# A change to a kernel

A Trainium2 kernel in raw Bass. Each change is traced through the code before it is run; then its result is given, and at the end why.

## The inputs

From the reference program:

~~~python
kernel_name = 'mk_gnn_preln_d4_gnn_r32_9aa2c1'
~~~

The reference program's inputs, by name, type and shape:

~~~text
x: float32 [3125, 256]
src: int32 [50000]
dst: int32 [50000]
edge_attr_5: float32 [50000, 5]
edge_weight: float32 [50000]
L0_gnn_edge_rep: float32 [6250, 256]
L0_gnn_W1: float32 [512, 256]
L0_gnn_g1: float32 [256]
L0_gnn_b1: float32 [256]
L0_gnn_W2a: float32 [256, 512]
L0_gnn_g2a: float32 [512]
L0_gnn_b2a: float32 [512]
L0_gnn_W2b: float32 [512, 256]
L0_gnn_g2b: float32 [256]
L0_gnn_b2b: float32 [256]
L0_gnn_epsilon: float32 []
L1_gnn_lin0_w: float32 [256, 256]
L1_gnn_lin0_b: float32 [256]
L1_gnn_conv_w: float32 [3, 256, 256]
L2_gnn_weight: float32 [256, 256]
L2_gnn_attn_l: float32 [4, 64]
L2_gnn_attn_r: float32 [4, 64]
L3_gnn_W1: float32 [256, 256]
L3_gnn_b1: float32 [256]
L3_gnn_W2: float32 [256, 256]
L3_gnn_b2: float32 [256]
L3_gnn_wa1: float32 [256]
L3_gnn_ba1: float32 [1]
L3_gnn_wa2: float32 [256]
L3_gnn_ba2: float32 [1]
~~~

## The kernel

This version passes the check below. Parts that the changes do not touch are left out, as marked.

~~~python
from contextlib import ExitStack
import concourse.bass as bass
from concourse import mybir
ALU = mybir.AluOpType
ACT = mybir.ActivationFunctionType
F32 = mybir.dt.float32
F32R = mybir.dt.float32r
BF16 = mybir.dt.bfloat16
F16 = mybir.dt.float16
U8 = mybir.dt.uint8
I32 = mybir.dt.int32
AX_X = mybir.AxisListType.X
P = 128
N = 3125
E = 50000
H = 256
NT = -(-N // P)
NP = NT * P
LAST = N - (NT - 1) * P
BLK = 448
NB = -(-N // BLK)
LD = NB * BLK
JH = H // P
NG = 7
NCH = 392
# ... lines 26 to 36 left out
SPARE = NP * LD
# ... lines 38 to 44 left out
UW = 2 * BLK
RING = 6
ROWS = 4
# ... lines 48 to 95 left out
UNITS = [(pi, *u) for pi in range(5) for u in units_of(pi)]
FIRST = [min(q for q, u in enumerate(UNITS) if u[0] == pi) for pi in range(5)] + [len(UNITS)]
def unit_keys(q):
    pi, gi, _, blocks = UNITS[q]
    return [(groups_of(pi)[gi][0], j, b) for j in range(JH) for b in blocks]
def group_keys(pi, gi):
    return [k for q in range(FIRST[pi], FIRST[pi + 1]) if UNITS[q][1] == gi and UNITS[q][2] == NT - 1 for k in unit_keys(q)]
def group_start(pi, gi):
    return min(q for q in range(FIRST[pi], FIRST[pi + 1]) if UNITS[q][1] == gi)
def psum_plan():
# ... lines 106 to 118 left out
    add("turn", [(0,)], "A")
    for q in range(FIRST[1]):
        if q + 1 < FIRST[1]:
            add("turn", [(q + 1,)], "A")
        if UNITS[q][2] == NT - 1:
            add("agg0", unit_keys(q), "V")
    add("h2", [(j, b) for j in range(2 * JH) for b in range(NB)], "A")
    add("h3", [(j, b) for j in range(JH) for b in range(NB)], "A")
    add("back0", pairs, "V")
    add("gT1", tg, "A")
    add("x0", [(j, b) for j in range(JH) for b in range(NB)], "A")
    add("x0n", pairs, "V")
    add("dinv", [(g,) for g in range(-(-NT // 4))], "V")
# ... lines 132 to 141 left out
    add("xi", [(j, b) for j in range(JH) for b in range(NB)], "A")
    add("a1", [(b,) for b in range(NB)], "A")
# ... lines 144 to 146 left out
def gnn_kernel(nc, x, src, dst, edge_weight, edge_rep, W1, g1, b1, W2a, g2a, b2a, W2b, g2b, b2b,
# ... lines 148 to 150 left out
    number = {(s, k): g for g, (s, k, _) in enumerate(plan)}
# ... lines 152 to 156 left out
    for g, (s, key, _) in enumerate(plan):
        if s in FRONT:
            k = FRONT_BANKS[g % len(FRONT_BANKS)]
        elif s == "turn":
# ... lines 161 to 168 left out
    with ExitStack() as ctx:
# ... lines 170 to 174 left out
        pairs = nc.dram_tensor("pairs", (SPARE + NG * P, 2), F32).ap()
        weights_rows = nc.dram_tensor("weights", (NP, LD), F32).ap()
        tab_p = nc.dram_tensor("tab_p", (NP, H), F32).ap()
# ... lines 178 to 180 left out
        tab_x = nc.dram_tensor("tab_x", (NP, XE), F32).ap()
        tab_l = nc.dram_tensor("tab_l", (NP, HEADS), F32).ap()
        pairs_rows = pairs[0:SPARE].rearrange("(r c) o -> r (c o)", c=LD)
# ... lines 184 to 200 left out
        RA, RB, RC, RD, RE, RF = (k * W_ for k in range(6))
        x_nat = view(RA, NT, H)
        g_nat = view(RB, NT, H)
        gT = view(RC, JH, NP)
        ring_at = -(-nc.sbuf_base // 32) * 32
        ring_t = sb("ring", [P, RING * UW])
        ring_r = nc.alloc_sbuf_tensor_at("ring_r", [P, RING * UW], F32R, offset=ring_at)
        ring = [ring_t[:, k * UW:(k + 1) * UW] for k in range(RING)]
# ... lines 209 to 227 left out
        q_nat, er_nat, erT = view(RD, NT, H), view(RE, NT, H), view(RF, JH, NP)
# ... lines 229 to 236 left out
        lane, slot = view(at, NCH), view(at + NCH, NCH); at += 2 * NCH
# ... lines 238 to 253 left out
        low = [view(at + k * P, P) for k in range(4)]
# ... lines 255 to 259 left out
        uT, h2T, h3T = view(RD, JH, NP), view(RE, 2 * JH, NP), view(RD, JH, NP)
        lhs_at = ((RB, RE), (RB, RC), (RB, RC), (RB, RC), (RB, RE))
        DR = (NB - 1) * BLK
        rows_at = (tuple(RF + DR + k * UW for k in range(ROWS)),) * 4 + (
            (RF + LD, RF + LD + UW, RD + ROWS * UW, RD + (ROWS + 1) * UW),)
        assert DR + ROWS * UW <= W_ and LD + 2 * UW <= W_ and (ROWS + 2) * UW <= W_
        supT, x0T, dinv_row = view(RD, JH, NP), view(RE, JH, NP), view(RF, DR)
        gT2 = view(RF, JH, NP)
        xt_nat, xt_edge = view(RD, NT, XW), view(RD + NT * XW, NT, XE)
        mix = view(RD, NT, H)
        xiT, xj_nat, a1row = view(RD, JH, NP), view(RE, NT, H), view(RF, LD)
        att = [view(RD + k * UW, UW) for k in range(ROWS)]
        att_low = [rounded(f"att_low{k}", RD + k * UW, UW) for k in range(ROWS)]
        assert 16 * P <= DR
        outT = view(RC, JH, NP)
# ... lines 275 to 307 left out
        ident = sb("ident", [P, P])
# ... lines 309 to 327 left out
        dinv = sb("dinv", [P, NT])
# ... lines 329 to 345 left out
        g_loaded, w1_signed, zeroed, conv_loaded = names(
            "g_loaded", "w1_signed", "zeroed", "conv_loaded")
# ... lines 348 to 376 left out
        ring_used, att_sig, att_mul = sem("ring_used"), sem("att_sig"), sem("att_mul")
        rows_high, rows_low = sem("rows_high"), sem("rows_low")
# ... lines 379 to 389 left out
        def nat(d, rows=NP):
# ... lines 391 to 394 left out
            return 0 if g < EARLY else g % 2
        def cells_free(g):
            return NG * (g if g <= EARLY else g - 1 if g > EARLY + 1 else 0)
        def bcast(v, n):
            return v.unsqueeze(2).to_broadcast([v.shape[0], v.shape[1], n])
        def empty_bank(eng, g, also=()):
            eng.wait_ge(filled, g + 1)
            return ps[bank_of[g]]
        def tiles_of(key, per):
            return range(key[-1] * per, min(NT, key[-1] * per + per))
# ... lines 405 to 410 stand in the diff
            pi, _, t, _ = UNITS[q]
            if t == NT - 1:
                eng.wait_ge(filled, number[PASSES[pi], unit_keys(q)[-1]] + 1)
            else:
                eng.wait_ge(ring_used, used_by[q + 1])
        def ring_slot(q):
            if UNITS[q][0] == 4:
                k = (q - FIRST[4]) % (RING // 2)
                return ring_t[:, 2 * k * UW:(2 * k + 2) * UW], pair_full[k], 16 * ((q - FIRST[4]) // (RING // 2) + 1)
            return ring[q % RING], ring_full[q % RING], 16 * (q // RING + 1)
        def counted(q):
            return ring_slot(q)[0][:, 0:2 * unit_width(q)].rearrange("p (c f) -> p c f", f=2)
        pair_no, n_pairs = [], 0
        for _, _, t, _ in UNITS[:FIRST[1]]:
# ... lines 425 to 433 left out
        def lhs_split(pi, part):
            return lhs_r[lhs_at[pi][part]][:, :].rearrange("p (t c) -> p t c", c=H)
        def rows_split(pi, q):
            return rows_r[rows_at[pi][q % ROWS]][:, :]
        def low_part(q):
            if UNITS[q][0] == 0:
                return rows_split(0, q)[:, BLK:UW]
            if UNITS[q][0] == 4:
                return att_low[(q - FIRST[4]) % ROWS][:, :]
            return ring_r[:, q % RING * UW:(q % RING + 1) * UW]
        def lhs_step(pi, s):
            return {0: 0, 2: NSPLIT, 3: NSPLIT + NPAIR, 4: NSPLIT + 2 * NPAIR}[pi] + s + 1
        def high_rows(q):
            pi, _, t, _ = UNITS[q]
            w = unit_width(q)
            slot, full, n = ring_slot(q)
            if pi == 4:
                nc.scalar.wait_ge(att_mul, q - FIRST[4] + 1)
            else:
                nc.scalar.wait_ge(full, n)
            if q >= ROWS:
                wait_unit_used(nc.scalar, q - ROWS)
            high = rows_split(pi, q)[:, 0:w]
            if pi == 0:
                nc.scalar.activation(high, counted(q)[:, :, 0], ACT.Copy).then_inc(rows_high, 1)
            elif pi == 4:
                nc.scalar.activation(high, att[(q - FIRST[4]) % ROWS][:, 0:w], ACT.Copy).then_inc(rows_high, 1)
            else:
                nc.scalar.activation(high, slot[:, 0:w], ACT.Identity,
                                     scale=dinv[:, t:t + 1]).then_inc(rows_high, 1)
        def low_rows(q):
            pi, _, t, _ = UNITS[q]
            w = unit_width(q)
            high, low = rows_split(pi, q)[:, 0:w].bitcast(F32), low_part(q)[:, 0:w]
            nc.vector.wait_ge(rows_high, q + 1)
            if pi == 0:
                nc.vector.tensor_tensor(low, counted(q)[:, :, 0], high, ALU.subtract).then_inc(rows_low, 1)
            elif pi == 4:
                nc.vector.tensor_tensor(low, att[(q - FIRST[4]) % ROWS][:, 0:w], high, ALU.subtract).then_inc(rows_low, 1)
            else:
                nc.vector.scalar_tensor_tensor(low, ring_slot(q)[0][:, 0:w], dinv[:, t:t + 1], high, ALU.mult,
                                               ALU.subtract).then_inc(rows_low, 1)
        def low_pass(pi, skip, drain, beside=lambda u: None):
            groups = range(1, len(groups_of(pi)))
            drains = {group_start(pi, gi) + DRAIN_AT: gi - 1 for gi in groups}
            for q in range(FIRST[pi] + skip, FIRST[pi + 1]):
                if q in drains:
                    drain(drains[q])
                low_rows(q)
                beside(q - FIRST[pi])
            drain(len(groups_of(pi)) - 1)
        block = ctx.enter_context(nc.Block())
        @block.sync
        def _(sp):
            sp.wait_ge(memset_done, 1)
            full = 3 * P * P
            for raw, dram in ((raw_dst, dst), (raw_src, src), (raw_w, edge_weight)):
                sp.dma_start(raw[:, 0:3, :], dram[0:full].rearrange("(b p e) -> p b e", p=P, e=P)).then_inc(raw_ready, 16)
                sp.dma_start(raw[0:ROWS_E - 3 * P, 3, :], dram[full:ROWS_E * P].rearrange("(p e) -> p e", e=P)).then_inc(raw_ready, 16)
                sp.dma_start(raw[ROWS_E - 3 * P:ROWS_E - 3 * P + 1, 3, 0:LAST_E],
                             dram[ROWS_E * P:E].unsqueeze(0)).then_inc(raw_ready, 16)
            sp.dma_start(absg[:, :], g1.unsqueeze(0).to_broadcast([P, H])).then_inc(g_loaded, 16)
            sp.dma_start(nb_row[:, :], b1.unsqueeze(0).to_broadcast([P, H])).then_inc(g_loaded, 16)
            sp.dma_start(epsc[:, 0:1], epsilon.unsqueeze(0).to_broadcast([P, 1])).then_inc(g_loaded, 16)
            sp.dma_start(w1[:, :, :], W1.rearrange("(j p) n -> p j n", p=P)).then_inc(w1_loaded, 16)
            sp.wait_ge(memset_done, 2)
# ... lines 500 to 508 stand in the diff
            sp.dma_start(tab_p[(NT - 1) * P + 48:N], g_nat[48:LAST, NT - 1, :]).then_inc(tables_stored, 16)
            sp.wait_ge(low_copied, 1)
            sp.dma_start(low_rows_d[0:3 * P].rearrange("(b p) e -> p b e", p=P),
                         low_sb[:, 0:3 * P].rearrange("p (b e) -> p b e", e=P)).then_inc(low_stored, 16)
            sp.dma_start(low_rows_d[3 * P:KS], low_sb[4 * P - KS:P, 3 * P:4 * P]).then_inc(low_stored, 16)
            sp.wait_ge(low_stored, 32)
            def load_cells(g):
                sp.wait_ge(same_ready, cells_free(g))
                k, _ = cells_slot(g)
                sp.dma_start(cells_b[k], cells[g * NG:(g + 1) * NG].rearrange("a e -> (a e)").unsqueeze(0).to_broadcast([P, NG * P])).then_inc(r_loaded[k], 16)
# ... lines 519 to 542 left out
                if i >= 3:
                    sp.wait_ge(m_sum, 4 * (i - 2))
                sp.dma_start(zin[i % 3], zbuf[:, 8 * i:8 * i + 8, :]).then_inc(z_loaded[i % 3], 16)
            def load_unit(q):
                pi, _, t, blocks = UNITS[q]
                slot, full, _ = ring_slot(q)
                n, c0 = unit_width(q), blocks[0] * BLK
                if pi == 4:
                    if q < FIRST[4] + RING // 2:
                        wait_unit_used(sp, FIRST[4] - 1)
                    else:
# ... lines 554 to 563 stand in the diff
                    return
                k, c0 = turn_slot(q), t // 2 * 2 * P
                n = min(2 * P, LD - c0)
                sp.wait_ge(drained_a, nth[number["turn", (q,)]])
                sp.dma_start(weights_rows[b * BLK:b * BLK + 3 * P, c0:c0 + n].rearrange("(i p) c -> p i c", p=P),
                             turned[k][:, 0:3, 0:n]).then_inc(turn_stored[k], 16)
                sp.dma_start(weights_rows[b * BLK + 3 * P:(b + 1) * BLK, c0:c0 + n],
                             turned[k][0:BLK - 3 * P, 3, 0:n]).then_inc(turn_stored[k], 16)
            def stream(pi):
                if pi == 1:
                    wait_turned(sp)
                    sp.dma_start(attn[:, 0, :], attn_l.rearrange("h d -> (h d)").unsqueeze(0).to_broadcast([P, H])).then_inc(gat_loaded, 16)
                    sp.dma_start(attn[:, 1, :], attn_r.rearrange("h d -> (h d)").unsqueeze(0).to_broadcast([P, H])).then_inc(gat_loaded, 16)
                    sp.dma_start(conv[:, :, :], conv_w.rearrange("l (j p) n -> p (l j) n", p=P)).then_inc(conv_loaded, 16)
                for q in range(FIRST[pi] + (RING if pi == 0 else 0), FIRST[pi + 1]):
                    load_unit(q)
                    if pi == 0 and q >= RING + TURN_LAG:
                        store_turned(q - RING - TURN_LAG)
                if pi == 0:
                    for q in range(FIRST[1] - RING - TURN_LAG, FIRST[1]):
# ... lines 584 to 590 stand in the diff
            sp.dma_start(w2a, W2a.rearrange("(j p) n -> p j n", p=P)).then_inc(w_loaded, 16)
            sp.dma_start(w2b, W2b.rearrange("(j p) n -> p j n", p=P)).then_inc(w_loaded, 16)
            sp.dma_start(lin0, lin0_w.rearrange("(j p) n -> p j n", p=P)).then_inc(w_loaded, 16)
            sp.dma_start(gatw[:, :, 0:H], gat_w.rearrange("(j p) n -> p j n", p=P)).then_inc(w_loaded, 16)
            sp.dma_start(w31, aW1.rearrange("(j p) n -> p j n", p=P)).then_inc(w_loaded, 16)
            sp.dma_start(w32, aW2.rearrange("(j p) n -> p j n", p=P)).then_inc(w_loaded, 16)
            for (name, n), v in zip(VECS, (g2a, b2a, g2b, b2b, lin0_b, ab1, wa1)):
                o = V0[name]
                sp.dma_start(vec[:, o:o + n], v.rearrange("(j p) -> p j", p=P)).then_inc(w_loaded, 16)
            sp.dma_start(epsc[:, 1:2], ba1.unsqueeze(0).to_broadcast([P, 1])).then_inc(w_loaded, 16)
            sp.dma_start(epsc[:, 2:3], ba2.unsqueeze(0).to_broadcast([P, 1])).then_inc(w_loaded, 16)
# ... lines 602 to 609 left out
            sp.wait_ge(filled, number["h3", (JH - 1, NB - 1)] + 1)
# ... lines 611 to 622 left out
        def _(pool):
            pool.memset(ident[:, :], 0.0).then_inc(consts_ready, 1)
            pool.memset(ones[:, :], 1.0).then_inc(consts_ready, 1)
            pool.wait_ge(consts_ready, 2)
            pool.affine_select(out=ident[:, :], in_=ident[:, :], compare_op=ALU.not_equal, fill=1.0,
# ... lines 628 to 638 left out
                if k % NG == 0:
                    pool.wait_ge(cells_ready, k // NG + 1)
                    wait(pool, cell_added, 16 * k)
                    pool.sem_inc(pool_go, 1)
                pool.indirect_dma_start(pairs, bass.IndirectOffsetOnAxis(ap=ix_c[:, k:k + 1], axis=0),
                                        vals[:, k, :], None, compute_op=ALU.add).then_inc(cell_added, 16)
            def gather(k):
                q = k // 2
                if q >= ZR and k % 2 == 0:
                    pool.wait_ge(z_acc, q - ZR + 1)
                    pool.wait_ge(z_stored[(q - ZR) // 2 % (ZR // 2)], 32 * (q // ZR))
# ... lines 650 to 656 stand in the diff
            pool.wait_ge(tables_stored, 16 * 4)
            pool.sem_inc(pool_go, 1)
            done = C_FIRST
            for k in range(KS):
                gather(k)
                if k % C_EVERY == C_EVERY - 1:
                    add_cell(done)
                    done += 1
            for k in range(done, NE):
                add_cell(k)
# ... lines 667 to 669 left out
            full = (NT - 1) * P
            for ix, dram in ((i_src, src), (i_dst, dst)):
                pool.dma_start(ix[:, 0:NT - 1], dram[0:full].rearrange("(t p) -> p t", p=P)).then_inc(gi_ready, 16)
                pool.dma_start(ix[0:LAST, NT - 1:NT], dram[full:N].unsqueeze(1)).then_inc(gi_ready, 16)
# ... lines 674 to 687 left out
        def _(act):
# ... lines 689 to 691 left out
            def layernorm(k, before=lambda q: None, stage=None, dest=None):
                def apply(q):
                    act.wait_ge(ln_scale, k * (NT // LG) + q + 1)
                    for t in range(q * LG, (q + 1) * LG):
                        act.activation(g_nat[:, t, :], x_nat[:, t, :], ACT.Relu, bias=sc[:, 3, t:t + 1],
                                       scale=sc[:, 2, t:t + 1]).then_inc(ln_out, 1)
# ... lines 698 to 700 left out
                def copy_groups(upto):
                    for g in range(copied[0], upto):
                        ts = tiles_of((g,), 4)
                        for j in range(JH):
                            bank = empty_bank(act, number[stage, (j, g)])
                            emptied(act.activation(dest[:, j, ts[0] * P:(ts[-1] + 1) * P], bank[:, 0:len(ts) * P], ACT.Copy))
# ... lines 707 to 723 left out
            def copy_rows(g):
                for t in tiles_of((g,), 4):
                    bank = empty_bank(act, number["xt", (t,)])
                    emptied(act.activation(xt_nat[:, t, :], bank[:, 0:XW], ACT.Copy))
            def copy_pairs(stage, dest):
                for g in range(-(-NT // 2)):
# ... lines 730 to 732 left out
                    emptied(act.activation(dest[:, ts[0]:ts[-1] + 1, :],
                                           bank[:, 0:len(ts) * H].rearrange("p (t c) -> p t c", c=H), ACT.Copy))
# ... lines 735 to 750 left out
            for g in range(-(-NT // 4)):
                ts = tiles_of((g,), 4)
                for j in range(JH):
                    bank = empty_bank(act, number["erT", (j, g)])
                    emptied(act.activation(erT[:, j, ts[0] * P:(ts[-1] + 1) * P], bank[:, 0:len(ts) * P], ACT.Copy))
# ... lines 756 to 763 left out
            for i in range(NBAT):
                act.wait_ge(unit_ready, i + 1)
                for c in range(8 * i, 8 * i + 8):
                    wait(act, sorted_n, c - 7)
                    h, u = hot_l[c % 8], unit_hot[i % 2][:, c % 8 * P:(c % 8 + 1) * P]
                    act.activation(h[:, 0:P], u, ACT.Copy, scale=pay1[:, c:c + 1])
                    act.activation(h[:, P:2 * P], u, ACT.Copy, scale=pay2[:, c:c + 1]).then_inc(lanes_ready, 1)
                if i % 3 == 0:
                    load_cells(EARLY + i // 3 + 2)
                if i == 30:
                    act.wait_ge(centred, 2)
                    act.wait_ge(tables_stored, 16 * 4)
                    act.activation(lhs_r[RB][:, :], q_nat, ACT.Copy).then_inc(q_high_ready, 1)
            for i in range(NPASS):
                for q in range(4 * i, 4 * i + 4):
                    act.wait_ge(z_ready, q + 1)
                    act.activation(zsq[q % SQ], zz[q % ZR], ACT.Square).then_inc(sq_ready, 1)
                    for c in (2 * q, 2 * q + 1) if i < NBAT else ():
# ... lines 782 to 784 left out
                        act.activation(low[c % 4], dist[c % 2], ACT.Relu, bias=1.0, scale=-1.0).then_inc(low_ready, 1)
# ... lines 786 to 790 left out
            def destinations(i):
                wait(act, m_sum, 4 * (i - 1))
                for c in range(8):
                    act.activation(hot_d[i % 2][:, c, :], cols[:, :], ACT.Abs, bias=s_low[:, 8 * i + c:8 * i + c + 1],
                                   scale=-1.0).then_inc(away_ready, 1)
                act.wait_ge(away_ready, 8 * (i + 1))
                act.activation(hot_d[i % 2], hot_d[i % 2], ACT.Relu, bias=1.0, scale=-1.0).then_inc(hotd_ready, 1)
# ... lines 798 to 800 left out
            act.activation(gT[:, :, :], gT[:, :, :], ACT.Identity, scale=epsc[:, 3:4]).then_inc(gT_scaled, 1)
            def high_lhs(pi, s, dest, got):
                act.wait_ge(lhs_in, lhs_step(pi, s))
                act.activation(dest, got, ACT.Copy).then_inc(lhs_high, 1)
            def high_step(pi, s):
                ts = slice(s * LG, (s + 1) * LG)
                got = en if pi == 0 else view(lhs_at[pi][1], NT, H)
                high_lhs(pi, s, lhs_split(pi, 0)[:, ts, :], got[:, ts, :])
            def high_pass(pi, skip):
                for q in range(FIRST[pi] + skip, FIRST[pi + 1]):
                    high_rows(q)
            def turn_out(q):
                t, k = UNITS[q][2], turn_slot(q)
                if t % 2 == 0:
                    wait(act, turn_stored[k], 32 * (pair_no[q] // TURN))
                bank = empty_bank(act, number["turn", (q,)])
                n = min(P, LD - t * P)
                emptied(act.activation(turned[k][:, :, t % 2 * P:t % 2 * P + n],
                                       bank.rearrange("p (i c) -> p i c", i=4)[:, :, 0:n], ACT.Copy))
            for q in range(FIRST[1]):
                if q % ROWS == 0 and q // ROWS < NSPLIT:
                    high_step(0, q // ROWS)
# ... lines 823 to 825 left out
            for q in range(FIRST[1] - TURN_LEAD, FIRST[1]):
                turn_out(q)
            for stage, dest, nj in (("h2", h2T, 2 * JH), ("h3", h3T, JH)):
                if stage == "h3":
                    act.wait_ge(filled, number["h2", (2 * JH - 1, NB - 1)] + 1)
                for j in range(nj):
                    for b in range(NB):
                        bank = empty_bank(act, number[stage, (j, b)])
                        emptied(act.activation(dest[:, j, b * BLK:(b + 1) * BLK], bank[:, 0:BLK], ACT.Copy))
# ... lines 835 to 838 left out
                    for b in range(NB):
                        act.activation(dest[:, j, b * BLK:(b + 1) * BLK], dest[:, j, b * BLK:(b + 1) * BLK], ACT.Relu,
                                       bias=sc[:, 3, j:j + 1], scale=sc[:, 2, j:j + 1]).then_inc(bnn_relu, 1)
            layernorm(1, stage="gT1", dest=gT)
            act.wait_ge(w_loaded, 16 * LOADS)
            act.wait_ge(bnn_relu, 3 * JH * NB)
            act.wait_ge(filled, number["h3", (JH - 1, NB - 1)] + 1)
            for j in range(JH):
                for b in range(NB):
# ... lines 848 to 850 left out
            for q in range(FIRST[1], FIRST[1] + ROWS):
                high_rows(q)
            for li in range(3):
                for gi in range(NPAIR) if li else ():
                    ts = slice(2 * gi, min(NT, 2 * gi + 2))
                    high_lhs(1 + li, gi, lhs_split(1, 0)[:, ts, :], out_pair[gi % 2][:, 0:ts.stop - ts.start, :])
                high_pass(1 + li, ROWS)
                if li < 2:
                    for q in range(FIRST[2 + li], FIRST[2 + li] + ROWS):
# ... lines 860 to 869 left out
            for j in range(JH):
                for b in range(NB):
                    bank = empty_bank(act, number["xi", (j, b)])
                    emptied(act.activation(xiT[:, j, b * BLK:(b + 1) * BLK], bank[:, 0:BLK], ACT.Identity,
                                           bias=vec[:, V0["ab1"] + j:V0["ab1"] + j + 1]))
            for b in range(NB):
                bank = empty_bank(act, number["a1", (b,)])
                emptied(act.activation(a1row[:, b * BLK:(b + 1) * BLK], bank[:, 0:BLK], ACT.Identity,
                                       bias=epsc[:, 1:2]))
            act.wait_ge(drained_a, nth[number["a1", (NB - 1,)]])
            def sigmoid(u):
                _, gi, t, blocks = UNITS[FIRST[4] + u]
                if u >= ROWS:
                    wait_unit_used(act, FIRST[4] + u - ROWS)
                if gi == 0 and blocks[0] == 0 and t % LG == 0:
                    act.wait_ge(xj_ready, t // LG + 1)
                c0, w = blocks[0] * BLK, unit_width(FIRST[4] + u)
                act.activation(att[u % ROWS][:, 0:w], a1row[:, c0:c0 + w], ACT.Sigmoid,
# ... lines 888 to 890 left out
            for q in range(FIRST[4], FIRST[5]):
                if q + AHEAD < FIRST[5]:
                    sigmoid(q + AHEAD - FIRST[4])
                high_rows(q)
        @block.tensor
        def _(pe):
            def open_bank(g):
                if prev_of[g] is not None:
                    pe.wait_ge(drained[plan[prev_of[g]][2]], nth[prev_of[g]])
                return ps[bank_of[g]]
            def to_T(stage, src_nat, done, base, behind=None):
                for gi in range(-(-NT // 4)):
                    for j in range(JH):
                        bank = open_bank(number[stage, (j, gi)])
                        ts = tiles_of((gi,), 4)
                        for t in ts:
                            if done is not None:
                                pe.wait_ge(done, base + t + 1)
                            m = pe.transpose(bank[:, (t - ts[0]) * P:(t - ts[0] + 1) * P],
                                             src_nat[:, t, j * P:(j + 1) * P], ident[:, :])
# ... lines 911 to 915 left out
            def node_rows(stage, lhs, rhs, width=H, per=2, nk=JH, base=0, block_ready=None):
                for gi in range(-(-NT // per)):
                    bank = open_bank(number[stage, (gi,)])
                    ts = tiles_of((gi,), per)
                    if block_ready:
                        wait_block(block_ready, min(NB - 1, ((ts[-1] + 1) * P - 1) // BLK))
                    for t in ts:
                        for k in range(nk):
                            m = pe.matmul(bank[:, (t - ts[0]) * width:(t - ts[0] + 1) * width],
                                          lhs[:, k, t * P:(t + 1) * P], rhs[:, base + k, :],
# ... lines 926 to 931 left out
            def node_cols(stage, w, rhs, nj, nk, relu_ready=None, block_ready=None):
                for j in range(nj):
                    for b in range(NB):
                        bank = open_bank(number[stage, (j, b)])
# ... lines 936 to 943 left out
            def back(stage, src_T, block_ready=None, tail=None, relu_ready=None):
                for gi in range(-(-NT // 2)):
                    bank = open_bank(number[stage, (gi,)])
                    ts = tiles_of((gi,), 2)
                    if block_ready:
                        wait_block(block_ready, min(NB - 1, ((ts[-1] + 1) * P - 1) // BLK))
                    if relu_ready is not None:
                        pe.wait_ge(bnn_relu, relu_ready + min(NB, -(-(ts[-1] + 1) * P // BLK)))
                    if tail and gi == NPAIR - 1:
                        pe.wait_ge(tail, 1)
                    for t in ts:
                        for j in range(JH):
                            o = (t - ts[0]) * H + j * P
                            m = pe.transpose(bank[:, o:o + P], src_T[:, j, t * P:(t + 1) * P], ident[:, :])
                    m.then_inc(filled, 1)
# ... lines 959 to 967 stand in the diff
                if pi == 0:
                    turn(0)
                for q in range(FIRST[pi], FIRST[pi + 1]):
                    if q + 1 < FIRST[1]:
                        turn(q + 1)
                    _, gi, t, blocks = UNITS[q]
                    if gi == 0 and blocks[0] == 0:
                        if pi == 1:
                            pe.wait_ge(drained_v, nth[number["x0n", (t // 2,)]])
# ... lines 977 to 985 stand in the diff
                                first = t == 0 and part == 0 and rows is high
                                last = t == NT - 1 and part == 1
                                bank = open_bank(g) if first else ps[bank_of[g]]
                                c = (b - blocks[0]) * BLK
                                m = pe.matmul(bank[:, 0:BLK], lhs[part], rows[:, c:c + BLK], start=first, stop=last)
                                if last:
                                    m.then_inc(filled, 1)
                    if t < NT - 1:
                        m.then_inc(ring_used, 1)
            def group_totals(g):
# ... lines 996 to 1005 left out
            for f, (flat, ready) in enumerate(((f_dst, (raw_cvt, 1)), (f_src, (raw_cvt, 2)), (raw_w, (raw_ready, 16 * 9)))):
                bank = open_bank(number["ix", (f,)])
                pe.wait_ge(*ready)
                for b in range(4):
                    m = pe.transpose(bank[:, b * P:(b + 1) * P], flat[:, b, :], ident[:, :])
                m.then_inc(filled, 1)
            bank = open_bank(number["base", (0,)])
# ... lines 1013 to 1025 left out
            for k, nat_t in enumerate((g_nat, q_nat)):
                bank = open_bank(number["mean", (k,)])
# ... lines 1028 to 1034 left out
            for i in range(NBAT):
# ... lines 1036 to 1042 left out
                if i == 0:
                    pe.wait_ge(tile_col, 1)
                    for b in range(4):
                        m = pe.matmul(ps[7][:, b * P:(b + 1) * P], t_col[:, b:b + 1].to_broadcast([P, P]), ident[:, :],
# ... lines 1047 to 1051 left out
            for b, o in enumerate((0, P, 2 * P, KS - P)):
                m = pe.transpose(ps[6][:, b * P:(b + 1) * P], s_low[:, o:o + P], ident[:, :])
# ... lines 1054 to 1065 left out
            def add_q(q):
# ... lines 1067 to 1070 left out
                for k in (2 * q, 2 * q + 1):
                    for part in (q_high, q_lo):
                        m = pe.matmul(ps[4 + q % 2][:, k % 2 * H:(k % 2 + 1) * H], oT[q // 4 % 2][:, k % 8 * P:(k % 8 + 1) * P],
                                      part[:, bass.ds(tiles[k], 1), :], start=part is q_high, stop=part is q_lo)
                m.then_inc(zq_done, 1)
            def degrees(c):
# ... lines 1077 to 1079 left out
                pe.matmul(deg_bank[:, 0:2 * NT], low[c % 4], hw[c // 8 % 2][:, c % 8, :], start=(c == 0), stop=(c == NCH - 1),
# ... lines 1081 to 1095 left out
            for part in range(2):
                for k in range(2):
                    o = (2 * part + k) * H
                    m = pe.matmul(stat_bank[:, part * H:(part + 1) * H], ones[:, :], zsum[:, o:o + H], start=(k == 0), stop=(k == 1))
            m.then_inc(stat_done, 1)
            pe.wait_ge(abs_a, 1)
            for j in range(JH):
                m = pe.transpose(ps[5][:, j * P:(j + 1) * P], absg[:, j * P:(j + 1) * P], ident[:, :])
# ... lines 1104 to 1116 left out
            node_cols("h3", w2b, h2T, JH, 2 * JH, relu_ready=(2 * JH - 1) * NB)
            back("back0", h3T, tail=tail0, relu_ready=(3 * JH - 1) * NB)
# ... lines 1119 to 1121 left out
            pe.wait_ge(drained_a, nth[number["x0", (JH - 1, NB - 1)]])
            pe.wait_ge(sup_tail, 1)
            back("x0n", x0T)
            for gi in range(-(-NT // 4)):
                bank = open_bank(number["dinv", (gi,)])
                ts = tiles_of((gi,), 4)
                for t in ts:
                    m = pe.matmul(bank[:, (t - ts[0]) * P:(t - ts[0] + 1) * P],
                                  dinv[:, t:t + 1].to_broadcast([P, P]), ident[:, :], start=True, stop=True)
# ... lines 1131 to 1137 left out
            def row_group(g):
                pe.wait_ge(drained_a, nth[number["gT2", (JH - 1, g)]])
                for t in tiles_of((g,), 4):
                    bank = open_bank(number["xt", (t,)])
# ... lines 1142 to 1150 left out
            for b in range(NB):
                bank = open_bank(number["a1", (b,)])
                for k in range(JH):
                    pe.wait_ge(xi_ready, k * NB + b + 1)
# ... lines 1155 to 1160 left out
        def _(v):
# ... lines 1162 to 1211 left out
            v.scalar_tensor_tensor(cell_cp, f_dst, float(LD), f_src, ALU.mult, ALU.add).then_inc(cells_ready_cp, 1)
# ... lines 1213 to 1219 left out
            do(v.scalar_tensor_tensor(t_nlo, t_hi, float(P), t_dst, ALU.mult, ALU.subtract))
# ... lines 1221 to 1223 left out
            do(v.scalar_tensor_tensor(t_cell, t_dst, float(LD), s_bank[:, 0:NCH], ALU.mult, ALU.add))
# ... lines 1225 to 1231 left out
            do(v.tensor_tensor(grouped(t_c), grouped(t_cell), spare_n, ALU.subtract))
# ... lines 1233 to 1237 left out
            do(v.tensor_tensor(scratch, t_w, cw4[:, :, 1], ALU.subtract))
            do(v.tensor_copy(cw4[:, :, 2], scratch))
            do(v.tensor_tensor(scratch, scratch, cw4[:, :, 2], ALU.subtract))
# ... lines 1241 to 1286 left out
            do(v.tensor_tensor(first, chunks_to, chunks_n, ALU.subtract))
# ... lines 1288 to 1314 left out
            do(v.tensor_copy(slot, int_a))
            def centre(k, nat_t):
# ... lines 1317 to 1319 left out
                v.tensor_tensor(nat_t, nat_t, mean_row.unsqueeze(1).to_broadcast([P, NT, H]), ALU.subtract).then_inc(centred, 1)
                v.wait_ge(centred, k + 1)
            def one_hots(i):
# ... lines 1323 to 1325 left out
                for c in range(8 * i, 8 * i + 8):
                    wait(v, sorted_n, c - 7)
                    v.tensor_scalar(hot_s[c % 8][:, :], steps[:, :], slot[:, c:c + 1], None, ALU.is_equal).then_inc(hot_ready, 1)
# ... lines 1329 to 1338 left out
            for i in range(NBAT):
# ... lines 1340 to 1342 left out
                if i == 33:
                    v.wait_ge(q_high_ready, 1)
                    v.tensor_tensor(q_low[:, :], q_nat.rearrange("p t c -> p (t c)"), lhs_r[RB][:, :].bitcast(F32), ALU.subtract).then_inc(q_ready, 1)
# ... lines 1346 to 1348 left out
                    group_cells(EARLY + i // 3)
            if NBAT % 3 == 1:
                group_cells(SORT_G - 1)
            v.wait_ge(sorted_n, NCH)
            t_int = tmp_s[0].bitcast(I32)
            do(v.tensor_scalar(t_int, sort_bank[0][:, 0:KS].bitcast(I32), 16, None, ALU.logical_shift_right))
            do(v.tensor_scalar(tmp_s[1], t_int, -float(PAT), None, ALU.add))
            do(v.tensor_scalar(tmp_s[0], tmp_s[1], 0.0, float(N + PAT), ALU.is_lt, ALU.mult))
            v.tensor_tensor(s_ix, tmp_s[0], tmp_s[1], ALU.add).then_inc(s_ix_ready, 1)
            v.tensor_scalar(s_low, sort_bank[1][:, 0:KS], -1.0, None, ALU.add).then_inc(s_low_ready, 1)
            v.wait_ge(tile_row, 1)
# ... lines 1360 to 1366 stand in the diff
                v.tensor_scalar(oT[i % 2][:, :], dr[i % 2][:, :], my_row, None, ALU.is_equal).then_inc(oT_ready, 1)
            def add_z(q):
                v.wait_ge(gathered[q % ZR], 32 * (q // ZR + 1))
                v.wait_ge(zq_done, q + 1)
                v.tensor_tensor(zz[q % ZR], ps[4 + q % 2], zz[q % ZR], ALU.add).then_inc(z_ready, 1)
            zacc2 = zacc.rearrange("p (a b) -> p a b", a=2)
            def sum_z(q):
                v.wait_ge(sq_ready, q + 1)
                if q == 0:
                    v.tensor_copy(zacc2, z_both(0)).then_inc(z_acc, 1)
                    return
# ... lines 1378 to 1406 left out
            do(v.scalar_tensor_tensor(var_t, stat_bank[:, H:2 * H], 1.0 / E, var_t, ALU.mult, ALU.subtract))
# ... lines 1408 to 1411 left out
            do(v.tensor_scalar(dinv[:, :], deg_bank[:, 0:NT], 0.0, None, ALU.is_gt))
            do(v.tensor_tensor(sc[:, 2, :], deg_bank[:, 0:NT], dinv[:, :], ALU.mult))
            do(v.tensor_tensor(sc[:, 2, :], sc[:, 2, :], dinv[:, :], ALU.subtract))
# ... lines 1415 to 1422 left out
            do(v.tensor_tensor(nb_row[:, :], mean_t, nb_row[:, :], ALU.subtract))
# ... lines 1424 to 1426 left out
            do(v.tensor_tensor(dinv[:, :], dinv[:, :], sc[:, 2, :], ALU.mult))
# ... lines 1428 to 1449 left out
            def low_lhs(pi, s, ts, got):
                v.wait_ge(lhs_high, lhs_step(pi, s))
                v.tensor_tensor(lhs_split(pi, 1)[:, ts, :], got, lhs_split(pi, 0)[:, ts, :].bitcast(F32),
                                ALU.subtract).then_inc(lhs_low, 1)
# ... lines 1454 to 1459 left out
            def edge_new(s):
                for t in range(s * LG, (s + 1) * LG):
                    last = v.scalar_tensor_tensor(en[:, t, :], nb_row[:, :], cnt[:, t:t + 1], en[:, t, :], ALU.mult, ALU.subtract)
# ... lines 1463 to 1470 left out
            for s in range(NSPLIT):
                edge_new(s)
                low_step(0, s)
                for q in range(s * ROWS, (s + 1) * ROWS):
# ... lines 1475 to 1477 left out
            low_pass(0, NSPLIT * ROWS, drain_agg0)
# ... lines 1479 to 1484 left out
            for r, (stage, src_T, nj, gam, bet) in enumerate((("h2", h2T, 2 * JH, "g2a", "b2a"), ("h3", h3T, JH, "g2b", "b2b"))):
                for j in range(nj):
                    for b in range(NB):
                        v.wait_ge(drained_a, nth[number[stage, (j, b)]])
                        last = v.bn_stats(stats[:, j * NB + b, :], src_T[:, j, b * BLK:min(N, (b + 1) * BLK)])
                    do(last)
                    do(v.bn_aggr(mv[:, j, :], stats[:, j * NB:(j + 1) * NB, :]))
# ... lines 1492 to 1496 left out
                    v.tensor_tensor(sc[:, 3, j:j + 1], vec[:, V0[bet] + j:V0[bet] + j + 1], sc[:, 3, j:j + 1], ALU.subtract).then_inc(bnn_scale, 1)
            v.memset(h3T[:, :, LD:NP], 0.0).then_inc(tail0, 1)
            layernorm(1, lambda q: add_pairs("back0", step_pairs(q)))
            v.wait_ge(filled, number["h3", (JH - 1, NB - 1)] + 1)
            v.memset(x0T[:, :, LD:NP], 0.0)
            v.memset(supT[:, :, LD:NP], 0.0).then_inc(sup_tail, 1)
            v.wait_ge(filled, number["x0", (JH - 1, NB - 1)] + 1)
            for gi in range(NPAIR):
                ts, got = pair_bank("x0n", gi)
                do(v.tensor_copy(lhs_split(1, 0)[:, ts, :], got))
                emptied(v.tensor_tensor(lhs_split(1, 1)[:, ts, :], got, lhs_split(1, 0)[:, ts, :].bitcast(F32),
                                        ALU.subtract))
            wait_turned(v)
            for gi in range(-(-NT // 4)):
                bank = empty_bank(v, number["dinv", (gi,)])
                o = gi * 4 * P
                end = min(o + 4 * P, LD)
                pieces = [(row, lo, max(o, lo), min(end, hi)) for row, lo, hi in ((dinv_row, 0, DR), (dinv_end, DR, LD))
# ... lines 1515 to 1520 left out
            after(number["dinv", (6,)])
            def drain_agg1(li, gi):
                for key in group_keys(1 + li, gi):
# ... lines 1524 to 1526 left out
                    scale_row = dinv_row[:, bs] if b < NB - 1 else dinv_end
# ... lines 1528 to 1530 left out
            def add_layers(u):
                if u % 2 == 0 and 0 <= (u - 8) // 2 < 2 * NPAIR:
                    gi, part = (u - 8) // 4, (u - 8) // 2 % 2
                    ts = slice(2 * gi, min(NT, 2 * gi + 2))
                    v.tensor_tensor(x_nat[:, ts, :], x_nat[:, ts, :], lhs_split(1, part)[:, ts, :].bitcast(F32), ALU.add).then_inc(x_added, 1)
                    v.wait_ge(x_added, (u - 8) // 2 + 1)
            for q in range(FIRST[1], FIRST[1] + ROWS):
                low_rows(q)
            for li in range(3):
                low_pass(1 + li, ROWS, lambda gi: drain_agg1(li, gi), add_layers if li == 2 else lambda u: None)
                if li < 2:
                    for q in range(FIRST[2 + li], FIRST[2 + li] + ROWS):
                        low_rows(q)
                for gi in range(NPAIR) if li < 2 else ():
# ... lines 1545 to 1548 left out
                    emptied(v.scalar_tensor_tensor(pair, got, 0.0, lhs_split(1, 0)[:, ts, :].bitcast(F32), ALU.max, ALU.add))
                    after(number[f"cv{li}", (gi,)])
                    v.tensor_tensor(pair, pair, lhs_split(1, 1)[:, ts, :].bitcast(F32), ALU.add).then_inc(lhs_in, 1)
# ... lines 1552 to 1561 left out
            def logits(q):
# ... lines 1563 to 1568 left out
                v.tensor_tensor(al[:, ts, :], al[:, ts, :], bcast(am[:, 0, ts], HEADS), ALU.subtract).then_inc(exp_in, 1)
# ... lines 1570 to 1608 left out
            for j in range(JH):
                for b in range(NB):
                    v.wait_ge(drained_a, nth[number["xi", (j, b)]])
                    bs = slice(b * BLK, (b + 1) * BLK)
                    v.scalar_tensor_tensor(xiT[:, j, bs], xiT[:, j, bs], 0.2, xiT[:, j, bs], ALU.mult,
                                           ALU.max).then_inc(xi_ready, 1)
            def drain_out(gi):
                for key in group_keys(4, gi):
                    bank = empty_bank(v, number["agg3", key])
                    _, j, b = key
                    emptied(v.tensor_copy(outT[:, j, b * BLK:(b + 1) * BLK], bank[:, 0:BLK]))
            def count_att(u):
                q = FIRST[4] + u
                w = unit_width(q)
                _, full, n = ring_slot(q)
                v.wait_ge(att_sig, u + 1)
                v.wait_ge(full, n)
                v.tensor_tensor(att[u % ROWS][:, 0:w], att[u % ROWS][:, 0:w], counted(q)[:, :, 0], ALU.mult).then_inc(att_mul, 1)
            for u in range(AHEAD):
                count_att(u)
            for q in range(FIRST[4], FIRST[5]):
                if q == group_start(4, 1) + DRAIN_AT:
                    drain_out(0)
                if q + AHEAD < FIRST[5]:
                    count_att(q + AHEAD - FIRST[4])
                low_rows(q)
            drain_out(1)
            v.memset(outT[:, :, LD:NP], 0.0).then_inc(out_t, 1)
            v.wait_ge(x_plus, 1)
            add_pairs("back3", range(NPAIR))
_INS = ['x', 'src', 'dst', 'edge_weight', 'L0_gnn_edge_rep', 'L0_gnn_W1', 'L0_gnn_g1', 'L0_gnn_b1', 'L0_gnn_W2a',
        'L0_gnn_g2a', 'L0_gnn_b2a', 'L0_gnn_W2b', 'L0_gnn_g2b', 'L0_gnn_b2b', 'L0_gnn_epsilon', 'L1_gnn_lin0_w',
# ... lines 1641 to 1659 left out
~~~

## The check

Each version is built for the chip and then run in the instruction-level simulator with its race detector on. The run must end, and the outputs must be finite and agree with the reference within bounds. A version can fail by a data race, a semaphore race, a deadlock, NaN or inf, wrong values, a read of memory that it has not written, or a refusal by the build. The simulator fills memory that was never written with NaN and refuses most reads of bytes that still belong to an earlier tile.

## Change 1, to the kernel above

~~~diff
--- before.py
+++ after.py
@@ -405,6 +405,8 @@
         used_by = [0]
         for u in UNITS:
             used_by.append(used_by[-1] + (u[2] < NT - 1))
+        def tile_rows(t):
+            return min(P, LD - t * P)
         def unit_width(q):
             return len(UNITS[q][3]) * BLK
         def wait_unit_used(eng, q):
@@ -500,9 +502,9 @@
             sp.dma_start(tab_p[N:NP], zeros[0:NP - N, 0:H]).then_inc(tables_stored, 16)
             wide = zeros.unsqueeze(1).to_broadcast([P, 2 * NB, BLK])
             for t in range(NT):
-                sp.dma_start(pairs_rows[t * P:(t + 1) * P].rearrange("r (a b) -> r a b", a=2 * NB), wide).then_inc(zeroed, 16)
+                n = tile_rows(t)
+                sp.dma_start(pairs_rows[t * P:t * P + n].rearrange("r (a b) -> r a b", a=2 * NB), wide[0:n]).then_inc(zeroed, 16)
             sp.dma_start(pairs[SPARE:SPARE + NG * P].rearrange("(p a) o -> p (a o)", p=P), zeros[:, 0:2 * NG]).then_inc(zeroed, 16)
-            sp.dma_start(weights_rows[LD:NP].rearrange("r (a b) -> r a b", a=NB), wide[0:NP - LD, 0:NB, :]).then_inc(zeroed, 16)
             sp.wait_ge(centred, 1)
             sp.dma_start(nat(tab_p), g_nat[:, 0:NT - 1, :]).then_inc(tables_stored, 16)
             sp.dma_start(tab_p[(NT - 1) * P:(NT - 1) * P + 48], g_nat[0:48, NT - 1, :]).then_inc(tables_stored, 16)
@@ -554,10 +556,11 @@
                         sp.wait_ge(att_mul, q - FIRST[4] - RING // 2 + 1)
                 elif q >= RING:
                     wait_unit_used(sp, q - RING)
+                rows = tile_rows(t)
                 if pi in (0, 4):
-                    sp.dma_start(slot[:, 0:2 * n], pairs_rows[t * P:(t + 1) * P, 2 * c0:2 * (c0 + n)]).then_inc(full, 16)
+                    sp.dma_start(slot[0:rows, 0:2 * n], pairs_rows[t * P:t * P + rows, 2 * c0:2 * (c0 + n)]).then_inc(full, 16)
                 else:
-                    sp.dma_start(slot[:, 0:n], weights_rows[t * P:(t + 1) * P, c0:c0 + n]).then_inc(full, 16)
+                    sp.dma_start(slot[0:rows, 0:n], weights_rows[t * P:t * P + rows, c0:c0 + n]).then_inc(full, 16)
             def store_turned(q):
                 _, _, t, (b,) = UNITS[q]
                 if t % 2 == 0 and t < NT - 1:
@@ -584,7 +587,7 @@
                         store_turned(q)
             sp.wait_ge(en_added, KS)
             sp.wait_ge(cells_ready, GRP)
-            sp.wait_ge(zeroed, 16 * (NT + 2))
+            sp.wait_ge(zeroed, 16 * (NT + 1))
             sp.wait_ge(cell_added, 16 * NE)
             for q in range(RING):
                 load_unit(q)
@@ -650,7 +653,7 @@
                     pool.sem_inc(pool_go, 1)
                 pool.indirect_dma_start(zz[q % ZR][:, k % 2 * H:(k % 2 + 1) * H], None, tab_p,
                                         bass.IndirectOffsetOnAxis(ap=s_ix[:, k:k + 1], axis=0)).then_inc(gathered[q % ZR], 16)
-            pool.wait_ge(zeroed, 16 * (NT + 2))
+            pool.wait_ge(zeroed, 16 * (NT + 1))
             for k in range(C_FIRST):
                 add_cell(k)
             pool.wait_ge(s_ix_ready, 1)
@@ -959,9 +962,9 @@
             def turn(q):
                 _, full, n = ring_slot(q)
                 pe.wait_ge(full, n)
-                bank = open_bank(number["turn", (q,)])
+                bank, rows = open_bank(number["turn", (q,)]), tile_rows(UNITS[q][2])
                 for i, (o, w) in enumerate(W3):
-                    m = pe.transpose(bank[0:w, i * P:(i + 1) * P], counted(q)[:, o:o + w, 1], ident[:, :])
+                    m = pe.transpose(bank[0:w, i * P:i * P + rows], counted(q)[0:rows, o:o + w, 1], ident[0:rows, 0:rows])
                 m.then_inc(filled, 1)
             def dense(pi):
                 name = PASSES[pi]
@@ -977,9 +980,10 @@
                         else:
                             pe.wait_ge(lhs_low, lhs_step(pi, t // LG if pi in (0, 4) else t // 2))
                     pe.wait_ge(rows_low, q + 1)
-                    high, low = rows_split(pi, q), low_part(q)
+                    n = tile_rows(t)
+                    high, low = rows_split(pi, q)[0:n], low_part(q)[0:n]
                     for j in range(JH):
-                        lhs = [lhs_split(pi, part)[:, t, j * P:(j + 1) * P] for part in range(2)]
+                        lhs = [lhs_split(pi, part)[0:n, t, j * P:(j + 1) * P] for part in range(2)]
                         for part, rows in ((0, high), (0, low), (1, high)):
                             for b in blocks:
                                 g = number[name, (groups_of(pi)[gi][0], j, b)]
@@ -1360,7 +1364,7 @@
             v.tensor_copy(tile_ix[0:1, :], ps[7][0:1, 0:KS]).then_inc(tile_ready, 1)
             v.wait_ge(low_T, 1)
             v.tensor_copy(low_sb[:, :], ps[6][:, :]).then_inc(low_copied, 1)
-            v.wait_ge(zeroed, 16 * (NT + 2))
+            v.wait_ge(zeroed, 16 * (NT + 1))
             def destination_T(i):
                 v.wait_ge(dr_loaded[i % 2], 16 * (i // 2 + 1))
                 wait(v, zq_done, 4 * (i - 1))
~~~

### Trace

1. The hunks, in order.
- `tile_rows(t) = min(P, LD - t * P)` is added.
- The zeroing of `pairs_rows` covers `n` rows per tile; the zeroing of `weights_rows[LD:NP]` goes, with one `zeroed` increment.
- `load_unit` fills `slot[0:rows]` from `pairs_rows` or `weights_rows`; the `full` increment is unchanged.
- SP, Pool and VectorE wait for `zeroed` at `16 * (NT + 1)`.
- `turn` transposes `counted(q)[0:rows]` into `bank[0:w, i * P:i * P + rows]` with `ident[0:rows, 0:rows]`.
- `dense` cuts `high`, `low` and `lhs` to partitions `0:n`.

2. Numbers. NT = 25, NP = 3200, NB = 7, LD = 3136, UW = 896. `tile_rows(0)` = 128, `tile_rows(12)` = 128, `tile_rows(23)` = min(128, 192) = 128, `tile_rows(24)` = 3136 − 3072 = 64. Only units with t = 24 change.

3. Does the `zeroed` count still match? Before: 25 tile DMAs, one spare DMA, one weights DMA, 27 × 16 = 432 = `16 * (NT + 2)`. After: 26 × 16 = 416 = `16 * (NT + 1)`. The three printed waits all move to 416, the full total, so no partial mix of DMAs meets it. The removed line carried no wait. Any further waiter would be in the lines left out.

4. Are the unzeroed `pairs_rows` rows 3136 to 3199 touched? The scatter index is built as `t_cell = t_dst * LD + ...`, and dst is below N = 3125, inside the zeroed rows 0 to 3135. The spare cells from `SPARE` on are still zeroed. How padding edges get their index is partly left out. `load_unit` at t = 24 reads `pairs_rows[3072:3136]`, all zeroed. `wide[0:64]` slices the partition dimension and has shape [64, 14, 448], equal to the destination.

5. Are `weights_rows` reads covered? `store_turned` writes rows `b * BLK` to `(b + 1) * BLK` for b = 0 to 6, rows 0 to 3135. The t = 24 load now reads rows 3072 to 3135 only, so the removed zeroing has no printed reader.

6. `turn` at t = 24. Input [64, w], identity [64, 64], output [w, 64] at column `i * P`; all start at partition 0, elements are 4 bytes. The reader `turn_out` takes `n = min(P, LD - t * P)` = 64 and `bank.rearrange(...)[:, :, 0:n]`, which is columns `i * 128` to `i * 128 + 63`, exactly those written. `store_turned` at t = 24 has c0 = 3072 and n = 64, consistent. The partitions written per `i` are unchanged.

7. `dense` at t = 24. Both operands span partitions 0 to 63, so the contraction is 64 deep, output still `bank[:, 0:BLK]` on 128 partitions. The dropped rows belong to nodes 3136 to 3199, whose adjacency rows were zero, so the sums keep their value. `start` stays at t = 0 and `stop` at t = 24.

8. Do K = 64 and K = 128 matmuls into one bank conflict? The Trainium skill, "PSUM — Partial Sum Buffer", says different row tiles may not write one bank at once, measured for tiles of one tiling mode. All t = 24 matmuls use the row tile at partition 0. A t = 23 matmul is full height, overlaps those array rows, and matmuls start and finish in program order by that page. The last matmul of t = 23 is part 1 into the j = 1 bank; the first of t = 24 goes to j = 0. No two disjoint row tiles arise.

9. The readers left at full height. `high_rows` reads `counted(q)[:, :, 0]` or `slot[:, 0:w]`, `low_rows` and `count_att` likewise, all 128 partitions. At t = 24 partitions 64 to 127 of the slot are not refreshed. Were they ever written? The first loads are `for q in range(RING): load_unit(q)`. `units_of` is left out, but `group_keys` and `start=first` at t == 0 show t running from 0 to 24 in a group, and pass 0 has one block per unit (`(b,) = UNITS[q]`). So q = 0 to 5 have t below 24 and write `slot[0:128, 0:896]`, all of `ring_t`. `ring_t` is a fixed tensor of a raw Bass kernel, so no earlier tile owns these bytes.

10. Are the stale bytes finite and harmless? In pass 0 they are earlier counts and weights. In passes 1 to 3 `low_rows` writes `low_part(q)` = `ring_r[:, q % RING * UW:...]` in place over the slot: `slot * dinv − high`, a small finite remainder. At t = 24 stale partitions hold such a remainder or older pair data, scaled by `dinv[:, 24:25]`, a column already read on 128 partitions. In pass 4 `count_att` multiplies a sigmoid by stale finite values. These results land in partitions 64 to 127 of `high`, `low` and `att`, which `dense` now excludes with `[0:n]`.

11. Do those partitions leak by reuse of the region? `rows_at` and `att` regions were already written with unit data on all 128 partitions for every t below 24, so later owners cannot rely on their contents.

12. Is the stale read ordered against its last writer? Before, the DMA stood between them. Take passes 1 to 3, unit q with t = 24: the last writer of partitions 64 to 127 is VectorE's `low_rows(q - 6)`, or an earlier one. The chain is `.then_inc(rows_low, 1)`, then `pe.wait_ge(rows_low, q + 1)` for unit q − 6, then `m.then_inc(ring_used, 1)` or `filled`, then `wait_unit_used(sp, q - RING)`, then the DMA with `.then_inc(full, 16)`, then `nc.scalar.wait_ge(full, n)`. The chain survives because the DMA still increments `full` by 16. VectorE's read and write follow `wait_ge(rows_high, q + 1)`.

13. Pass 0 and pass 4. In pass 0 the last writer is the DMA of unit q − 6, which ScalarE waited on through `full` earlier. In pass 4 each pair slot is loaded after `wait_unit_used(sp, FIRST[4] - 1)`, and `count_att` has `v.wait_ge(full, n)`; the t = 24 units read what DMAs three or more units earlier wrote, already awaited by VectorE. The following writer, a full DMA, waits on `wait_unit_used` or `att_mul` as before.

14. Do the `full` counts change with 64 partitions? The Trainium skill, "DMA: Bandwidth & Descriptors", states that a DMA brings its semaphore to 16 whatever number of engines it uses, and only the full 16 means landed. The waits `16 * (q // RING + 1)` use full multiples with one DMA in flight per slot.

15. Weighing. Counts match, every DRAM read stays inside written rows, and PSUM reads match the narrowed transposes. The riskiest new access is the read of stale partitions 64 to 127 of a ring slot by `high_rows`, `low_rows` and `count_att` at t = 24. It is closed by the first six full loads, by `wait_ge(full, n)` behind `wait_unit_used(sp, q - RING)`, and by `rows_split(pi, q)[0:n], low_part(q)[0:n]` discarding the results. A build refusal of the 64-row float32r matmul is a smaller risk on which the Trainium skill does not say. The version is expected to pass.

Verdict before the run: it passes the check (chance of passing: 80 in 100).

### Result

The version read memory that it had not written, or went out of bounds.

~~~text
RuntimeError: Attempt to read data for sbuf tensor ring (id: 7) accessed memory that's potentially conflicting with
  - ring_r_49 (line 207, 
~~~

## Trying a fix

The message, cut after `line 207,`, names a read through `ring` of bytes that belong to `ring_r`, allocated on line 207 at `ring_at`, over `ring_t`. In passes 1 to 3 `low_rows` writes `low_part(q)`, a `ring_r` slice, on all 128 partitions. Formerly the next load rewrote them all through `ring`. At t = 24, `tile_rows` is 3136 - 3072 = 64, so the changed `slot[0:rows, 0:n]` load leaves partitions 64 to 127 with `ring_r`. `high_rows` then reads `slot[:, 0:w]`, and `low_rows` reads the slot too. Finite values and sound waits do not help. The repair can keep every reader within the loaded rows. Cutting the readers, as `dense` already is, keeps the short load; `count_att` and the pass 0 readers have the same slip.

~~~diff
--- before.py
+++ after.py
@@ -456,23 +456,25 @@
             if q >= ROWS:
                 wait_unit_used(nc.scalar, q - ROWS)
-            high = rows_split(pi, q)[:, 0:w]
+            r = tile_rows(t)
+            high = rows_split(pi, q)[0:r, 0:w]
             if pi == 0:
-                nc.scalar.activation(high, counted(q)[:, :, 0], ACT.Copy).then_inc(rows_high, 1)
+                nc.scalar.activation(high, counted(q)[0:r, :, 0], ACT.Copy).then_inc(rows_high, 1)
             elif pi == 4:
-                nc.scalar.activation(high, att[(q - FIRST[4]) % ROWS][:, 0:w], ACT.Copy).then_inc(rows_high, 1)
+                nc.scalar.activation(high, att[(q - FIRST[4]) % ROWS][0:r, 0:w], ACT.Copy).then_inc(rows_high, 1)
             else:
-                nc.scalar.activation(high, slot[:, 0:w], ACT.Identity,
-                                     scale=dinv[:, t:t + 1]).then_inc(rows_high, 1)
+                nc.scalar.activation(high, slot[0:r, 0:w], ACT.Identity,
+                                     scale=dinv[0:r, t:t + 1]).then_inc(rows_high, 1)
         def low_rows(q):
             pi, _, t, _ = UNITS[q]
             w = unit_width(q)
-            high, low = rows_split(pi, q)[:, 0:w].bitcast(F32), low_part(q)[:, 0:w]
+            r = tile_rows(t)
+            high, low = rows_split(pi, q)[0:r, 0:w].bitcast(F32), low_part(q)[0:r, 0:w]
             nc.vector.wait_ge(rows_high, q + 1)
             if pi == 0:
-                nc.vector.tensor_tensor(low, counted(q)[:, :, 0], high, ALU.subtract).then_inc(rows_low, 1)
+                nc.vector.tensor_tensor(low, counted(q)[0:r, :, 0], high, ALU.subtract).then_inc(rows_low, 1)
             elif pi == 4:
-                nc.vector.tensor_tensor(low, att[(q - FIRST[4]) % ROWS][:, 0:w], high, ALU.subtract).then_inc(rows_low, 1)
+                nc.vector.tensor_tensor(low, att[(q - FIRST[4]) % ROWS][0:r, 0:w], high, ALU.subtract).then_inc(rows_low, 1)
             else:
-                nc.vector.scalar_tensor_tensor(low, ring_slot(q)[0][:, 0:w], dinv[:, t:t + 1], high, ALU.mult,
+                nc.vector.scalar_tensor_tensor(low, ring_slot(q)[0][0:r, 0:w], dinv[0:r, t:t + 1], high, ALU.mult,
                                                ALU.subtract).then_inc(rows_low, 1)
         def low_pass(pi, skip, drain, beside=lambda u: None):
@@ -1628,5 +1630,6 @@
                 v.wait_ge(att_sig, u + 1)
                 v.wait_ge(full, n)
-                v.tensor_tensor(att[u % ROWS][:, 0:w], att[u % ROWS][:, 0:w], counted(q)[:, :, 0], ALU.mult).then_inc(att_mul, 1)
+                r = tile_rows(UNITS[q][2])
+                v.tensor_tensor(att[u % ROWS][0:r, 0:w], att[u % ROWS][0:r, 0:w], counted(q)[0:r, :, 0], ALU.mult).then_inc(att_mul, 1)
             for u in range(AHEAD):
                 count_att(u)
~~~

At t = 24 all printed ring readers now stop at partition 64, exactly what the load wrote through `ring`, and `dense` reads exactly the rows that `high_rows` and `low_rows` produce. Every operand still starts at partition 0, and no semaphore count changes. `sigmoid` still writes all of `att`, which is harmless. The remaining risk is a left-out reader of the ring or row buffers, or a later fault in pass 4 that this stop hid; both look small. Chance of passing: 88 in 100.

The patched version passed the check.

The run confirms that cutting the readers cures the fault, by simulation and not on a chip. It gives up nothing of the change. "`count_att` and the pass 0 readers have the same slip" goes too far: `ring_r` is first written in pass 1, and in pass 4 the uncovered rows were likely last loaded through `ring_t` (`units_of` is left out). No run tested those cuts alone. `sigmoid` still writes rows that nothing printed uses at t = 24.

## Why change 1 failed

The deciding rule comes from the check and the message: for most reads, bytes last written under one tensor's name may not be read in the simulator under another's until they are rewritten under that other name. Before the change the full-height load `slot[:, 0:n]` did so ahead of every read.

By the code only the checker objects: the read is ordered, and `dense` drops those partitions with `[0:n]` (not run on a chip).

The trace in hindsight. Step 9 went wrong: "`ring_t` is a fixed tensor of a raw Bass kernel, so no earlier tile owns these bytes." It assumed that the slot has one name, although the allocation of `ring_r` at `offset=ring_at` is printed.

Step 10 quoted the in-place write to `ring_r`, and step 12 named `low_rows(q - 6)` as the last writer of partitions 64 to 127. They tested only finiteness and ordering. Neither asked under which name the bytes were last written, although the check states that most reads of an earlier tile's bytes are refused.

Step 15's "closed by the first six full loads" is therefore false: `ring_r` writes come after those loads. The counts of steps 2 and 3 hold. The other risk named, the 64-row float32r matmul, did not arise: the failing version was built and stopped only in the run, and the patched version keeps that matmul and passes.

To carry over. When a load into a reused slot is narrowed, in partitions or in columns, list every reader that still reaches past what the load writes and find under which tensor name the uncovered bytes were last written. If an aliased tensor wrote them, the simulator refuses most such reads, even when the read is ordered and its result is discarded.
